# A change to a kernel

A Trainium2 kernel in Tile. Each change is traced through the code before it is run; then its result is given, and at the end why.

## The inputs

From the reference program:

~~~python
kernel_name = 'mk_gnn_resnorm_d1_gnn_r8_718a2d'
~~~

The reference program's inputs, by name, type and shape:

~~~text
x: float32 [6250, 64]
src: int32 [206250]
dst: int32 [206250]
edge_attr_64: float32 [206250, 64]
L0_gnn_Wq: float32 [3, 64, 64]
L0_gnn_bq: float32 [3, 64]
L0_gnn_Wk: float32 [3, 64, 64]
L0_gnn_bk: float32 [3, 64]
L0_gnn_Wv: float32 [3, 64, 64]
L0_gnn_bv: float32 [3, 64]
L0_gnn_We: float32 [3, 64, 64]
L0_gnn_Ws: float32 [3, 64, 64]
L0_gnn_bs: float32 [3, 64]
L0_gnn_ln_gamma: float32 [2, 64]
L0_gnn_ln_beta: float32 [2, 64]
~~~

## The kernel

This version passes the check below. Parts that the changes do not touch are left out, as marked.

~~~python
from contextlib import ExitStack
import concourse.bass as bass
import concourse.tile as tile
from concourse import mybir
from concourse.bass import ds
from concourse.masks import make_identity
from concourse._compat import with_exitstack
F32 = mybir.dt.float32
I32 = mybir.dt.int32
BF16 = mybir.dt.bfloat16
AF = mybir.ActivationFunctionType
ALU = mybir.AluOpType
AX = mybir.AxisListType
ENG = mybir.EngineType
P = 128
D = 64
L = 3
T = 4
CH = T * P
BIG = 1.0e30
M_INIT = -1.0e20
NONE = 1.0e6
EPS = 1e-5
W = 32
BITS = 5
FAR = 2.0**100
GS = 4
LB = 4
FB = 6
KB = 8
PICKS = (1, 2)
LEAD = 4
@with_exitstack
def general_path(
    ctx: ExitStack,
    tc: tile.TileContext,
    x: bass.AP,
# ... lines 38 to 52 left out
):
    nc = tc.nc
    N = out.shape[0]
    NB = x.shape[0] // P
    NC = dst.shape[0]
    GS = 4
    groups = [(g, min(GS, NB - g)) for g in range(0, NB, GS)]
    J = -(-NC * NB // P)
    const = ctx.enter_context(tc.tile_pool(name="const", bufs=1))
    dram = ctx.enter_context(tc.tile_pool(name="dram", bufs=1, space=bass.MemoryType.DRAM))
    state = ctx.enter_context(tc.tile_pool(name="state", bufs=1))
    psum = ctx.enter_context(tc.tile_pool(name="psum", bufs=2, space=bass.MemoryType.PSUM))
    def ps(tag):
        return psum.tile([P, 512], F32, tag=tag, name=f"ps_{tag}")
    ident = const.tile([P, P], F32, name="ident")
    make_identity(nc, ident)
    wcat = const.tile([D, L, 3 * D], F32, name="wcat")
    bcat = const.tile([P, L, 3 * D], F32, name="bcat")
# ... lines 71 to 74 left out
    wq = const.tile([D, L, D], F32, name="wq")
    nc.sync.dma_start(wq, Wq.rearrange("l i o -> i l o"))
    bqT = const.tile([D, L], F32, name="bqT")
    with nc.allow_non_contiguous_dma(reason="three columns"):
        nc.scalar.dma_start(bqT, bq.rearrange("l o -> o l"))
    we = const.tile([D, L, D], F32, name="we")
    nc.sync.dma_start(we, We.rearrange("l i o -> i l o"))
    ev = const.tile([P, L, D], F32, name="ev")
    nc.sync.dma_start(ev[D:P], We.rearrange("l i o -> i l o"))
    eq = const.tile([D, L, P], F32, name="eq")
    pw = ps("a")
    for i in range(L):
        nc.vector.tensor_copy(ev[:D, i, :], ident[:D, :D])
# ... lines 88 to 90 left out
    gb = const.tile([P, L - 1, 2, D], F32, name="gb")
    nc.scalar.dma_start(gb[:, :, 0, :], gamma.partition_broadcast(P))
    nc.scalar.dma_start(gb[:, :, 1, :], beta.partition_broadcast(P))
    eps = const.tile([P, 1], F32, name="eps")
    nc.vector.memset(eps, EPS)
    src_sb = const.tile([P, NC * T], I32, name="src_sb")
    nc.scalar.dma_start(src_sb, src)
    y = state.tile([P, NB, D], F32, name="y")
    nc.sync.dma_start(y, x.rearrange("(b p) d -> p b d", p=P))
    sk = state.tile([P, NB, D], F32, name="sk")
    qq = state.tile([P, NB * P], F32, name="qq")
    acc = state.tile([P, NB * P], F32, name="acc")
    meta = state.tile([P, NB, 3], F32, name="meta")
    pairs = dram.tile([P * J, 2], I32, name="pairs")
    n_pairs = const.tile([1, 1], I32, name="n_pairs")
    with tc.tile_pool(name="plan", bufs=1) as plan:
        NK = -(-NC // P)
        rows = plan.tile([P, NK, CH], I32, name="rows")
        first = plan.tile([P, NK], F32, name="first")
        last = plan.tile([P, NK], F32, name="last")
        nc.vector.memset(first, NONE)
        nc.vector.memset(last, -1.0)
        for k in range(NK):
            n = min(P, NC - k * P)
            nc.sync.dma_start(rows[:n, k, :], dst[k * P : k * P + n, :])
            nc.vector.tensor_reduce(first[:n, k : k + 1], rows[:n, k, :], AX.X, ALU.min)
            nc.vector.tensor_reduce(last[:n, k : k + 1], rows[:n, k, :], AX.X, ALU.max)
        nc.vector.tensor_scalar(first, first, -float(P), None, ALU.add)
        base = plan.tile([P, NB], F32, name="base")
        nc.gpsimd.iota(base, pattern=[[P, NB]], base=0, channel_multiplier=0, allow_small_or_imprecise_dtypes=True)
        chunk = plan.tile([P, NK], F32, name="chunk")
        nc.gpsimd.iota(chunk, pattern=[[P, NK]], base=0, channel_multiplier=1, allow_small_or_imprecise_dtypes=True)
        c_lo = plan.tile([P, NK], F32, name="c_lo")
        nc.vector.tensor_scalar(c_lo, chunk, -NONE, None, ALU.add)
        c_hi = plan.tile([P, NK], F32, name="c_hi")
        nc.vector.tensor_scalar(c_hi, chunk, 1.0, None, ALU.add)
        p_lo, p_hi = ps("a"), ps("s")
        for k in range(NK):
            has = plan.tile([P, NB], F32, tag="has", bufs=2, name="has")
            nc.vector.tensor_scalar(has, base, first[:, k : k + 1], None, ALU.is_gt)
            nc.vector.scalar_tensor_tensor(has, base, last[:, k : k + 1], has, ALU.is_le, ALU.mult)
            for col, p in ((c_lo, p_lo), (c_hi, p_hi)):
                m = plan.tile([P, NB], F32, tag="m", bufs=4, name="m")
                nc.vector.tensor_scalar(m, has, col[:, k : k + 1], None, ALU.mult)
                nc.tensor.transpose(p[:NB, k * P : (k + 1) * P], m, ident)
        span = plan.tile([NB, 3], F32, name="span")
        nc.vector.tensor_reduce(span[:, 0:1], p_lo[:NB, : NK * P], AX.X, ALU.min)
        nc.vector.tensor_scalar(span[:, 0:1], span[:, 0:1], NONE, None, ALU.add)
        nc.vector.tensor_reduce(span[:, 1:2], p_hi[:NB, : NK * P], AX.X, ALU.max)
        nc.vector.tensor_tensor(span[:, 2:3], span[:, 1:2], span[:, 0:1], ALU.subtract)
        nc.vector.tensor_scalar(span[:, 2:3], span[:, 2:3], 0.0, None, ALU.max)
        ones = plan.tile([NB, P], F32, name="ones")
        nc.vector.memset(ones, 1.0)
        spread = plan.tile([NB, 2, P], F32, name="spread")
        nc.vector.tensor_scalar(spread[:, 0, :], ones, span[:, 0:1], None, ALU.mult)
        nc.vector.tensor_scalar(spread[:, 1, :], ones, span[:, 2:3], None, ALU.mult)
        upto = plan.tile([NB, NB], F32, name="upto")
# ... lines 148 to 150 left out
        )
        p_end, p_first = ps("p"), ps("g")
        nc.tensor.matmul(p_end[:, :NB], spread[:, 1, :], upto, start=True, stop=True)
        nc.tensor.matmul(p_first[:, :NB], spread[:, 0, :], ident[:NB, :NB], start=True, stop=True)
        end = plan.tile([P, NB], F32, name="end")
        nc.vector.tensor_copy(end, p_end[:, :NB])
        shift = plan.tile([P, NB], F32, name="shift")
        nc.vector.tensor_copy(shift, p_first[:, :NB])
        step = plan.tile([P, NB], F32, name="step")
        if NB > 1:
            nc.vector.tensor_tensor(shift[:, 1:], shift[:, 1:], end[:, : NB - 1], ALU.subtract)
            nc.vector.tensor_tensor(step[:, : NB - 1], shift[:, 1:], shift[:, : NB - 1], ALU.subtract)
        pair = plan.tile([P, J], F32, name="pair")
        nc.gpsimd.iota(pair, pattern=[[1, J]], base=0, channel_multiplier=J, allow_small_or_imprecise_dtypes=True)
        of_b = plan.tile([P, J], F32, name="of_b")
        nc.vector.memset(of_b, 0.0)
        of_c = plan.tile([P, J], F32, name="of_c")
        nc.vector.tensor_scalar(of_c, pair, shift[:, 0:1], None, ALU.add)
        for b in range(NB - 1):
            past = plan.tile([P, J], F32, tag="past", bufs=2, name="past")
            nc.vector.tensor_scalar(past, pair, end[:, b : b + 1], None, ALU.is_ge)
            nc.vector.tensor_tensor(of_b, of_b, past, ALU.add)
            nc.vector.scalar_tensor_tensor(of_c, past, step[:, b : b + 1], of_c, ALU.mult, ALU.add)
        both = plan.tile([P, J, 2], I32, name="both")
        nc.vector.tensor_copy(both[:, :, 0], of_b)
# ... lines 176 to 187 left out
    def norm(pool, t, i):
        stat = pool.tile([P, NB], F32, tag="stat", name="stat", bufs=2)
        sq = pool.tile([P, NB, D], F32, tag="sq", name="sq", bufs=1)
        nc.vector.tensor_reduce(stat, t, AX.X, ALU.add)
        nc.vector.tensor_scalar(stat, stat, 1.0 / D, None, ALU.mult)
        nc.vector.tensor_tensor(t, t, stat.unsqueeze(2).to_broadcast([P, NB, D]), ALU.subtract)
        nc.scalar.activation(sq, t, AF.Square)
        var = pool.tile([P, NB], F32, tag="stat", name="var", bufs=2)
        nc.vector.tensor_reduce(var, sq, AX.X, ALU.add)
        nc.scalar.activation(var, var, AF.Sqrt, bias=eps, scale=1.0 / D)
        nc.vector.reciprocal(var, var)
        nc.vector.tensor_tensor(t, t, var.unsqueeze(2).to_broadcast([P, NB, D]), ALU.mult)
        if i is not None:
            for k, op in ((0, ALU.mult), (1, ALU.add)):
                nc.vector.tensor_tensor(t, t, gb[:, i, k : k + 1, :].to_broadcast([P, NB, D]), op)
    for layer in range(L):
        table = dram.tile([NB * P, 2 * D], F32, name=f"table{layer}")
        with tc.tile_pool(name=f"node{layer}", bufs=2) as work:
            for g, n in groups:
# ... lines 207 to 209 left out
                xT = work.tile([D, GS * P], F32, name="xT")
# ... lines 211 to 213 left out
                qT = work.tile([D, GS * P], F32, name="qT")
# ... lines 215 to 218 left out
                kv = work.tile([P, GS, 2 * D], F32, name="kv")
# ... lines 220 to 237 left out
        with tc.tile_pool(name=f"ahead{layer}", bufs=1) as ahead, tc.tile_pool(name=f"edge{layer}", bufs=2) as work:
# ... lines 239 to 246 left out
                feat = pipe.intermediate_tile([P, T, 3 * D], F32, name="feat")
# ... lines 248 to 260 left out
            def attend(pipe, iv, loaded):
# ... lines 262 to 269 left out
                cur = work.tile([P, 3], F32, name="cur", bufs=3)
                nc.vector.tensor_copy(cur, meta[:, ds(b, 1), :])
                q = work.tile([P, P], F32, name="q", bufs=3)
# ... lines 273 to 276 left out
                featT = work.tile([P, CH], F32, name="featT")
# ... lines 278 to 280 left out
                score = work.tile([P, CH], F32, name="score")
                nc.vector.tensor_scalar(score, to, cur[:, 0:1], -BIG, ALU.not_equal, ALU.mult)
                new = work.tile([P, 2], F32, name="new", bufs=3)
# ... lines 284 to 293 left out
                neg = work.tile([P, 1], F32, name="neg", bufs=3)
                nc.vector.tensor_scalar(neg, new[:, 0:1], -1.0, None, ALU.mult)
                keep = work.tile([P, 1], F32, name="keep", bufs=3)
                nc.scalar.activation(keep, cur[:, 1:2], AF.Exp, bias=neg)
                total_p = work.tile([P, 1], F32, name="total_p", bufs=3)
                prob = work.tile([P, CH], F32, name="prob")
# ... lines 300 to 303 left out
                probT = work.tile([P, CH], F32, name="probT")
# ... lines 305 to 317 left out
        with tc.tile_pool(name=f"post{layer}", bufs=2) as work:
            inv = work.tile([P, NB], F32, name="inv", bufs=1)
            nc.vector.tensor_scalar(inv, meta[:, :, 2], 1.0e-30, None, ALU.max)
            nc.vector.reciprocal(inv, inv)
            for g, n in groups:
                w = work.tile([P, GS, P], F32, name="w")
# ... lines 324 to 332 left out
                wT = work.tile([P, GS * P], F32, name="wT")
# ... lines 334 to 348 left out
    with tc.tile_pool(name="end", bufs=1) as work:
        x0 = work.tile([P, NB, D], F32, name="x0")
        nc.sync.dma_start(x0, x.rearrange("(b p) d -> p b d", p=P))
        top = work.tile([P, NB], F32, name="top")
        nc.vector.tensor_reduce(top, y, AX.X, ALU.max)
        nc.vector.tensor_tensor(y, y, top.unsqueeze(2).to_broadcast([P, NB, D]), ALU.subtract)
        ex = work.tile([P, NB, D], F32, name="ex")
        nc.scalar.activation(ex, y, AF.Exp)
        lse = work.tile([P, NB], F32, name="lse")
# ... lines 358 to 387 left out
):
    nc = tc.nc
    N = out.shape[0]
    NB = x.shape[0] // P
    NC = dst.shape[0]
    NK = -(-NC // P)
    R = P + 2
# ... lines 395 to 408 left out
    const = ctx.enter_context(tc.tile_pool(name="const", bufs=1))
    dram = ctx.enter_context(tc.tile_pool(name="dram", bufs=1, space=bass.MemoryType.DRAM))
    state = ctx.enter_context(tc.tile_pool(name="state", bufs=1))
    psum = ctx.enter_context(tc.tile_pool(name="psum", bufs=2, space=bass.MemoryType.PSUM))
    inputs = ctx.enter_context(tc.tile_pool(name="inputs", bufs=2))
    picks = ctx.enter_context(tc.tile_pool(name="picks", bufs=2))
    feats = ctx.enter_context(tc.tile_pool(name="feats", bufs=FB))
    tos = ctx.enter_context(tc.tile_pool(name="tos", bufs=3))
    turns = ctx.enter_context(tc.tile_pool(name="turns", bufs=1))
    ahead = ctx.enter_context(tc.tile_pool(name="ahead", bufs=3))
    work = ctx.enter_context(tc.tile_pool(name="work", bufs=2))
    small = ctx.enter_context(tc.tile_pool(name="small", bufs=3))
    nodes = ctx.enter_context(tc.tile_pool(name="nodes", bufs=2))
    def ps(tag):
        return psum.tile([P, 512], F32, tag=tag, name=f"ps_{tag}", bufs={"a": 3, "x": 2}.get(tag, 1))
    xins = [inputs.tile([P, NB, D], F32, name="xin")]
    start = inputs.tile([P, NB, D], F32, name="xin").rearrange("p b d -> p (b d)")
    MOST = max(PICKS)
    def picked(layer, k):
        return PICKS[k % len(PICKS)] if batches[k][1] == LB and (layer or k >= LEAD) else 0
    xts = [x] + [dram.tile([NB * P, D], F32, name=f"x{i}") for i in range(1, L)]
    HEAD = FB * LB * T
    src_a = const.tile([P, HEAD], I32, name="src_a")
    nc.sync.dma_start(src_a, src[:, :HEAD])
    src_b = const.tile([P, NC * T], I32, name="src_b")
    loaded = {}
    def fetch(layer, k):
        c0, m = batches[k]
        feat = feats.tile([P, LB, T, 2 * D], F32, name="feat")
        nc.sync.dma_start(
            feat[:, :m, :, D:].rearrange("p c t d -> p (c t) d"),
            ea[c0 : c0 + m].rearrange("c (t p) d -> p (c t) d", p=P),
        )
        loaded[layer, k] = feat
    def gather(layer, k):
        c0, m = batches[k]
        feat = loaded[layer, k]
        index = src_a if (c0 + m) * T <= HEAD else src_b
        for c in range(m):
            for t in range(T):
                if m == LB and c * T + t >= LB * T - picked(layer, k):
                    continue
                i = (c0 + c) * T + t
                nc.gpsimd.indirect_dma_start(
                    out=feat[:, c, t, :D],
                    out_offset=None,
                    in_=xts[layer][:, :],
                    in_offset=bass.IndirectOffsetOnAxis(ap=index[:, i : i + 1], axis=0),
                )
    ident = const.tile([P, P], F32, name="ident")
    make_identity(nc, ident)
    count = const.tile([P, 1], F32, name="count")
# ... lines 461 to 463 left out
    for k in range(NK):
        n = min(P, NC - k * P)
        nc.sync.dma_start(rows[k][:n, :], dst[k * P : k * P + n, :])
    ke = const.tile([D, 2, L, D], F32, name="ke")
    nc.scalar.dma_start(ke[:, 0], Wk.rearrange("l i o -> i l o"))
    nc.scalar.dma_start(ke[:, 1], We.rearrange("l i o -> i l o"))
    wq = const.tile([D, L, D], F32, name="wq")
    nc.scalar.dma_start(wq, Wq.rearrange("l i o -> i l o"))
    bqT = const.tile([D, L], F32, name="bqT")
    bkT = const.tile([D, L], F32, name="bkT")
# ... lines 474 to 476 left out
    ws = const.tile([D, L, D + 1], F32, name="ws")
    nc.scalar.dma_start(ws[:, :, :D], Ws.rearrange("l i o -> i l o"))
    sb = const.tile([P, L, D + 1], F32, name="sb")
    nc.scalar.dma_start(sb[:, :, :D], bs.partition_broadcast(P))
    def rows_of(g, n):
        y = nodes.tile([P, GS, D], F32, name="xr")[:, :n]
        nc.sync.dma_start(y, x[g * P : (g + n) * P, :].rearrange("(j p) d -> p j d", p=P))
        return y
    def enter(b0, b1):
        nc.sync.dma_start(xins[0][:, b0:b1], x[b0 * P : b1 * P, :].rearrange("(j p) d -> p j d", p=P))
# ... lines 487 to 493 left out
    spans = dram.tile([NK * P, 2], F32, name="spans")
    places = dram.tile([NC, BITS + 1, CH], BF16, name="places")
    base = const.tile([1, NC], I32, name="base")
    ends = turns.tile([1, NC, 2], F32, name="ends")
    span = const.tile([P, NK, 2], F32, name="span")
    tables = [dram.tile([(NB + 1) * P, R], F32, name=f"part{h}") for h in range(2)]
    empty = const.tile([P, R], F32, name="empty")
    qq = dram.tile([P, (NB + 1) * P], F32, name="qq")
    sk = state.tile([P, NB, D + 1], F32, name="sk")
    eps = const.tile([P, 1], F32, name="eps")
    def locate(k):
        n = min(P, NC - k * P)
        place = turns.tile([P, CH], F32, name="place")
        nc.vector.tensor_scalar(place[:n], rows[k][:n], float(N), span[:n, k, 0:1], ALU.min, ALU.subtract)
        bits = turns.tile([P, BITS + 1, CH], BF16, name="bits")
        nc.vector.memset(bits[:, BITS, :], 1.0)
        for b in reversed(range(BITS)):
            nc.vector.tensor_scalar(bits[:n, b, :], place[:n], 2.0**b, None, ALU.is_ge)
            if b:
                nc.vector.scalar_tensor_tensor(place[:n], bits[:n, b, :], -(2.0**b), place[:n], ALU.mult, ALU.add)
            yield
        nc.sync.dma_start(places[k * P : k * P + n], bits[:n])
    own = const.tile([P, 1], F32, name="own")
    nc.vector.tensor_copy(own, count)
    bit = const.tile([P, BITS + 1], F32, name="bit")
    for b in (6, 5) + tuple(reversed(range(BITS))):
        h = bit[:, min(b, BITS) : min(b, BITS) + 1]
        nc.vector.tensor_scalar(h, own, 2.0**b, None, ALU.is_ge)
        nc.vector.scalar_tensor_tensor(own, h, -(2.0**b), own, ALU.mult, ALU.add)
# ... lines 523 to 525 left out
    code = const.tile([P, LB * (BITS + 1)], F32, name="code")
    nc.vector.memset(code, 0.0)
    for j in range(LB):
        nc.vector.tensor_copy(
            code[j * W : (j + 1) * W, j * (BITS + 1) : (j + 1) * (BITS + 1)], bit[j * W : (j + 1) * W, :]
        )
    pc = ps("a")
    nc.tensor.transpose(pc[: LB * (BITS + 1), :P], code, ident)
    codeT = const.tile([LB * (BITS + 1), P], BF16, name="codeT")
    nc.vector.tensor_scalar(codeT, pc[: LB * (BITS + 1), :P], FAR, None, ALU.mult)
    nc.vector.memset(eps, EPS)
    nc.vector.memset(empty, 0.0)
    nc.vector.memset(empty[:, P : P + 1], -M_INIT)
    nc.vector.memset(span, 0.0)
    for k in range(NK):
        n = min(P, NC - k * P)
        nc.vector.tensor_reduce(span[:n, k, 0:1], rows[k][:n, :], AX.X, ALU.min)
        nc.vector.tensor_reduce(span[:n, k, 1:2], rows[k][:n, :], AX.X, ALU.max)
    nc.vector.tensor_scalar(span, span, float(N), None, ALU.min)
    nc.scalar.dma_start(qq[:, NB * P :], empty[:, :P])
    nc.sync.dma_start(spans.rearrange("(k p) two -> p k two", p=P), span)
# ... lines 547 to 549 left out
    eq = const.tile([D, L, P], F32, name="eq")
    def widen(i):
        pw = ps("a")
        for h in range(2):
            nc.tensor.transpose(pw[:D, h * D : (h + 1) * D], ke[:, h, i, :], ident[:D, :D])
        nc.vector.tensor_copy(eq[:, i, :], pw[:D, :P])
        nc.tensor.transpose(pw[:D, P : P + D], wq[:, i, :], ident[:D, :D])
        wqT = turns.tile([D, D], F32, name="wqT")
        nc.vector.tensor_copy(wqT, pw[:D, P : P + D])
        nc.tensor.matmul(pw[:D, P + D : P + D + 1], wqT, bkT[:, i : i + 1], start=True, stop=True)
        nc.tensor.matmul(
            pw[:, P + D + 1 : P + D + 2],
            bqT[:, i : i + 1].to_broadcast([D, P]),
            bkT[:, i : i + 1],
            start=True,
            stop=True,
        )
        nc.vector.tensor_scalar(ws[:, i, D:], pw[:D, P + D : P + D + 1], D**-0.5, None, ALU.mult)
        nc.vector.tensor_scalar(sb[:, i, D:], pw[:, P + D + 1 : P + D + 2], D**-0.5, None, ALU.mult)
    def judge():
        for _ in range(8):
            yield
        first, last = ends[:, :, 0], ends[:, :, 1]
        need = start[0:1, NK * CH : NK * CH + NC]
        nc.vector.memset(need, 0.0)
        for (g, n), c in zip(groups, done):
            if c < NC:
                nc.vector.memset(need[:, c:], float((g + n) * P))
                yield
        have = start[0:1, NK * CH + NC : NK * CH + 2 * NC]
        nc.vector.memset(have, float((GS - 1) * P))
        for k in range(2, len(groups) + 1):
            nodes_ready = (groups[k][0] - 1) * P if k < len(groups) else NB * P
            nc.vector.memset(have[:, 6 + k :], float(nodes_ready))
            yield
        odd = turns.tile([1, 4, NC], BF16, name="odd")
        nc.vector.memset(odd, 0.0)
        nc.vector.tensor_tensor(odd[:, 0, :], last, first, ALU.subtract)
        nc.vector.tensor_scalar(odd[:, 0, :], odd[:, 0, :], float(W), None, ALU.is_ge)
        yield
        if NC > 2:
            nc.vector.tensor_tensor(odd[:, 1, : NC - 2], last[:, : NC - 2], first[:, 2:], ALU.is_ge)
        nc.vector.tensor_tensor(odd[:, 2, :], need, first, ALU.is_gt)
        yield
        nc.vector.tensor_tensor(odd[:, 3, :], first, have, ALU.is_gt)
        worst = turns.tile([1, 1], F32, name="worst")
        nc.vector.tensor_reduce(worst, odd.rearrange("o k c -> o (k c)"), AX.X, ALU.max)
        nc.vector.tensor_copy(irregular, worst)
    ve = const.tile([P, L, D], F32, name="ve")
    bvb = const.tile([P, L, D], F32, name="bvb")
    gb = const.tile([P, L - 1, 2, D], F32, name="gb")
    NT = NC // LB
    NH = -(-NB // KB)
    steps = [P * 2**b for b in range((NB - 1).bit_length())]
    LOW = KB.bit_length() - 1
    assert NT <= P
    keyT = const.tile([NT, MOST * P], F32, name="keyT")
    which = const.tile([P, MOST, NT, KB], BF16, name="which")
    rank = const.tile([P, NH], F32, name="rank")
    nc.gpsimd.iota(rank, pattern=[[P, NH]], base=0, channel_multiplier=1, allow_small_or_imprecise_dtypes=True)
    def keys():
        nc.scalar.dma_start(src_b, src)
        yield
        key = turns.tile([P, MOST, NT], F32, name="key")
        low = turns.tile([P, MOST, NT], F32, name="low")
        h = turns.tile([P, 2, MOST, NT], F32, name="bits_of")
        tiles = src_b[:, : NT * LB * T].rearrange("p (k t) -> p t k", t=LB * T)
        nc.vector.tensor_copy(key, tiles[:, LB * T - MOST :, :])
        nc.vector.memset(low, 0.0)
        for b in reversed(range(len(steps))):
            nc.vector.tensor_scalar(h[:, 0], key, float(steps[b]), None, ALU.is_ge)
            nc.vector.scalar_tensor_tensor(key, h[:, 0], -float(steps[b]), key, ALU.mult, ALU.add)
            if b < LOW:
                nc.vector.scalar_tensor_tensor(low, h[:, 0], 2.0**b, low, ALU.mult, ALU.add)
            elif b == len(steps) - 1:
                nc.vector.tensor_scalar(h[:, 1], h[:, 0], float(steps[b - LOW]), None, ALU.mult)
            else:
                nc.vector.scalar_tensor_tensor(h[:, 1], h[:, 0], float(steps[b - LOW]), h[:, 1], ALU.mult, ALU.add)
            yield
        if len(steps) > LOW:
            nc.vector.tensor_tensor(key, key, h[:, 1], ALU.add)
        for b in range(KB):
            nc.vector.tensor_scalar(which[:, :, :, b], low, float(b), None, ALU.is_equal)
        yield
        pt = ps("p")
        for s in range(MOST):
            nc.tensor.transpose(pt[:NT, s * P : (s + 1) * P], key[:, s, :], ident)
        nc.vector.tensor_copy(keyT, pt[:NT, : MOST * P])
    hots = {}
    def aim(layer, k):
        if k >= len(batches) or not picked(layer, k):
            return
        n = picked(layer, k) * P
        pk = ps("p")[:, :n]
        nc.tensor.matmul(
            pk, ident[:NT, k : k + 1].to_broadcast([NT, P]), keyT[:, MOST * P - n :], start=True, stop=True
        )
        hot = picks.tile([P, NH, MOST * P], F32, name="hot")
        for h in reversed(range(NH)):
            nc.vector.tensor_scalar(hot[:, h, :n], pk, rank[:, h : h + 1], None, ALU.is_equal)
        hots[layer, k] = hot
    def pick(layer, k):
        if k >= len(batches) or not picked(layer, k):
            return
        hot = hots.pop((layer, k))
        n = picked(layer, k)
        for s in range(n):
            px = ps("x").rearrange("p (b d) -> p b d", b=KB)
            for h in range(NH):
                b0, b1 = h * KB, min((h + 1) * KB, NB)
                nc.tensor.matmul(
                    px[:, : b1 - b0, :].rearrange("p b d -> p (b d)"),
# ... lines 662 to 666 left out
                if h == NH // 2:
                    yield
            rows = picks.tile([P, KB, D], F32, name="rows_of_b", bufs=1)
            nc.vector.tensor_tensor(
                rows, px, which[:, MOST - n + s, k, :].unsqueeze(2).to_broadcast([P, KB, D]), ALU.mult
            )
            nc.vector.tensor_reduce(
                loaded[layer, k][:, LB - 1, T - n + s, :D], rows.rearrange("p b d -> p d b"), AX.X, ALU.add
            )
            yield
    def late():
        for g, n in groups + [(NB, 1)]:
            for h in range(2):
                nc.scalar.dma_start(
                    tables[h][g * P : (g + n) * P, :].rearrange("(b p) c -> p b c", p=P),
                    empty.unsqueeze(1).to_broadcast([P, n, R]),
                )
            if g == 0:
# ... lines 685 to 689 left out
            elif g // GS < L:
                widen(g // GS)
            yield
        for k in range(1, NK):
            yield from locate(k)
    def project(layer, g, n, y):
        pt = ps("a")
        for j in range(n):
            nc.tensor.transpose(pt[:D, j * P : (j + 1) * P], y[:, j, :], ident)
        xT = nodes.tile([D, GS * P], F32, name="xT")
        nc.vector.tensor_copy(xT[:, : n * P], pt[:D, : n * P])
        yield
        pq = ps("a")
        nc.tensor.matmul(pq[:D, : n * P], wq[:, layer, :], xT[:, : n * P], start=True, stop=True)
        qT = nodes.tile([D, GS * P], F32, name="qT")
        nc.scalar.activation(qT[:, : n * P], pq[:D, : n * P], AF.Identity, bias=bqT[:, layer : layer + 1])
        pk = ps("g")[:, : n * (D + 1)].rearrange("p (j c) -> p j c", j=n)
        for j in range(n):
            nc.tensor.matmul(pk[:, j, :], xT[:, j * P : (j + 1) * P], ws[:, layer, :], start=True, stop=True)
        pe = ps("p")
        nc.tensor.matmul(pe[:, : n * P], eq[:, layer, :], qT[:, : n * P], start=True, stop=True)
        qs = nodes.tile([P, GS * P], F32, name="qs")
        nc.scalar.activation(qs[:, : n * P], pe[:, : n * P], AF.Copy, scale=D**-0.5)
        nc.sync.dma_start(qq[:, g * P : (g + n) * P], qs[:, : n * P])
        nc.vector.tensor_tensor(
            sk[:, g : g + n, :], pk, sb[:, layer : layer + 1, :].to_broadcast([P, n, D + 1]), ALU.add
        )
    def begin(g, n):
        yield from project(0, g, n, xins[0][:, g : g + n])
    def norm(t, n, i):
        stat = small.tile([P, GS, nc.vector.BN_STATS_DIM], F32, name="stat")
        mv = small.tile([P, GS, nc.vector.BN_AGGR_DIM], F32, name="mv")
        for j in range(n):
            nc.vector.bn_stats(out=stat[:, j, :], in_=t[:, j, :])
        for j in range(n):
            nc.vector.bn_aggr(out=mv[:, j, :], in_=stat[:, j, :])
        dev = small.tile([P, GS], F32, name="dev")[:, :n]
        nc.scalar.activation(dev, mv[:, :n, 1], AF.Sqrt, bias=eps)
        yield
        nc.vector.reciprocal(dev, dev)
        for j in range(n):
            nc.vector.tensor_scalar(
                t[:, j, :], t[:, j, :], mv[:, j, 0:1], dev[:, j : j + 1], ALU.subtract, ALU.mult
            )
        if i is not None:
            for k, op in ((0, ALU.mult), (1, ALU.add)):
                nc.vector.tensor_tensor(t, t, gb[:, i, k : k + 1, :].to_broadcast([P, n, D]), op)
    def finish(layer, g, n):
        at_end = g + n == NB
        both = nodes.tile([P, 2, GS, R], F32, name="both")
        for h in range(2):
            nc.sync.dma_start(
                both[:, h, :n, :], tables[h][g * P : (g + n) * P, :].rearrange("(j p) c -> p j c", p=P)
            )
        xr = rows_of(g, n) if layer == L - 1 else None
        yield
        mm = small.tile([P, 2, GS], F32, name="mm")[:, :, :n]
        qb = sk[:, g : g + n, D].unsqueeze(1).to_broadcast([P, 2, n])
        nc.vector.tensor_tensor(mm, qb, both[:, :, :n, P], ALU.subtract)
        top = small.tile([P, GS], F32, name="top")[:, :n]
        nc.vector.tensor_tensor(top, mm[:, 0], mm[:, 1], ALU.max)
        nc.vector.tensor_tensor(mm, mm, top.unsqueeze(1).to_broadcast([P, 2, n]), ALU.subtract)
        nc.scalar.activation(mm, mm, AF.Exp)
        if at_end and layer < L - 1:
            nc.scalar.preload_act_table(AF.Sqrt)
        yield
        w = nodes.tile([P, 2, GS, P], F32, name="w", bufs=1)
        nc.vector.tensor_tensor(
            w[:, :, :n, :], both[:, :, :n, :P], mm.unsqueeze(3).to_broadcast([P, 2, n, P]), ALU.mult
        )
        nc.vector.tensor_tensor(w[:, 0, :n], w[:, 0, :n], w[:, 1, :n], ALU.add)
        yield
        pt = ps("a")
        for j in range(n):
            nc.tensor.transpose(pt[:, j * P : (j + 1) * P], w[:, 0, j, :], ident)
        wT = nodes.tile([P, GS * P], F32, name="wT")
        nc.scalar.copy(wT[:, : n * P], pt[:, : n * P])
        el = small.tile([P, 2, GS], F32, name="el")[:, :, :n]
        nc.vector.tensor_tensor(el, mm, both[:, :, :n, P + 1], ALU.mult)
        inv = small.tile([P, GS], F32, name="inv")
        has = small.tile([P, GS], F32, name="has")[:, :n]
# ... lines 771 to 774 left out
        vb = nodes.tile([P, GS, D], F32, name="vb")[:, :n]
        nc.vector.tensor_tensor(
            vb,
            bvb[:, layer : layer + 1, :].to_broadcast([P, n, D]),
            has.unsqueeze(2).to_broadcast([P, n, D]),
            ALU.mult,
        )
        nc.vector.tensor_tensor(vb, vb, sk[:, g : g + n, :D], ALU.add)
        yield
        po = ps("g")[:, : n * D].rearrange("p (j d) -> p j d", d=D)
        for j in range(n):
            nc.tensor.matmul(po[:, j, :], wT[:, j * P : (j + 1) * P], ve[:, layer, :], start=True, stop=True)
        if layer < L - 1:
            if g == 0:
                xins.append(inputs.tile([P, NB, D], F32, name="xin"))
            y = xins[layer + 1][:, g : g + n]
        else:
            y = nodes.tile([P, GS, D], F32, name="y")[:, :n]
# ... lines 793 to 797 left out
        if layer < L - 1:
            yield from norm(y, n, layer)
            nc.sync.dma_start(
                xts[layer + 1][g * P : (g + n) * P, :].rearrange("(j p) d -> p j d", p=P), y
            )
            written.add((layer, g))
            yield
            yield from project(layer + 1, g, n, y)
            return
        top = small.tile([P, GS], F32, name="high")[:, :n]
        nc.vector.tensor_reduce(top, y, AX.X, ALU.max)
        nc.vector.tensor_tensor(y, y, top.unsqueeze(2).to_broadcast([P, n, D]), ALU.subtract)
        ex = nodes.tile([P, GS, D], F32, name="ex")[:, :n]
        nc.scalar.activation(ex, y, AF.Exp)
        if at_end:
            nc.scalar.preload_act_table(AF.Ln)
        nc.vector.tensor_tensor(y, y, xr, ALU.add)
        yield
        lse = small.tile([P, GS], F32, name="lse")
        nc.vector.tensor_reduce(lse[:, :n], ex, AX.X, ALU.add)
        nc.scalar.activation(lse[:, :n], lse[:, :n], AF.Ln)
        if at_end:
            nc.scalar.preload_act_table(AF.Sqrt)
        yield
        for j in range(n):
            nc.vector.tensor_scalar(y[:, j, :], y[:, j, :], lse[:, j : j + 1], None, ALU.subtract)
        yield from norm(y, n, None)
        full = min(n, N // P - g)
        if full:
            nc.sync.dma_start(out[g * P : (g + full) * P, :].rearrange("(j p) d -> p j d", p=P), y[:, :full])
        if full < n:
            nc.sync.dma_start(out[(g + full) * P :, :], y[: N - (g + full) * P, full, :])
    active = []
    written = set()
    def advance():
        for g in list(active):
            if next(g, active) is active:
                active.remove(g)
    class Unit:
        def __init__(self, layer, c, m):
            self.layer, self.c, self.m = layer, c, m
            self.b = []
            self.featT = []
            self.q = ahead.tile([P, LB, W], F32, name="q")
            self.to = tos.tile([LB * (BITS + 1), CH], BF16, name="to")
            nc.sync.dma_start(
                self.to[: m * (BITS + 1), :], places[c : c + m].rearrange("c b e -> (c b) e")
            )
        def ask(self, j):
            c = self.c + j
            b = nc.values_load(
                base[0:1, c : c + 1],
                engines=(ENG.SP,),
                min_val=0,
                max_val=NB * P,
                skip_runtime_bounds_check_because="the least of a chunk's nodes, NB*128 at most",
            )
            self.b.append(b)
            nc.sync.dma_start(self.q[:, j, :], qq[:, ds(b, W)])
        def feat(self, j):
            c = self.c + j
            return loaded[self.layer, c // LB][:, c % LB]
        def turn(self, j):
            featT = work.tile([P, CH], F32, name="featT", bufs=LB + 2)
            self.featT.append(featT)
            pt = ps("a")
            for t in range(T):
                nc.tensor.transpose(pt[:, t * P : (t + 1) * P], self.feat(j)[:, t, :], ident)
            nc.scalar.copy(featT, pt)
        def scores(self):
            k, n = self.m * (BITS + 1), self.m * W
            self.p_s = ps("s")
            nc.tensor.matmul(self.p_s[:n], codeT[:k, :n], self.to[:k, :], start=True, stop=False)
            for j in range(self.m):
                nc.tensor.matmul(
                    self.p_s[j * W : (j + 1) * W, :], self.q[:, j, :], self.featT[j], start=False, stop=True
                )
            self.part = work.tile([P, R], F32, name="part", bufs=4)
            top = small.tile([P, 1], F32, name="most")
            nc.vector.tensor_reduce(top[:n], self.p_s[:n], AX.X, ALU.max)
            neg = self.part[:n, P : P + 1]
            nc.vector.tensor_scalar(neg, top[:n], -1.0, -M_INIT, ALU.mult, ALU.min)
            self.prob = work.tile([P, CH], F32, name="prob")
            nc.scalar.activation(
                self.prob[:n], self.p_s[:n], AF.Exp, bias=neg, accum_out=self.part[:n, P + 1 : P + 2]
            )
        def weights(self):
            n = self.m * W
            p_t = ps("p").rearrange("p (t n) -> p t n", t=T)
            for t in range(T):
                nc.tensor.transpose(p_t[:, t, :n], self.prob[:n, t * P : (t + 1) * P], ident[:n, :n])
            self.probT = work.tile([P, T, P], F32, name="probT")
            nc.vector.tensor_copy(self.probT[:, :, :n], p_t[:, :, :n])
        def sums(self):
            p_g = ps("g")
            for t in range(T):
                for j in range(self.m):
                    nc.tensor.matmul(
                        p_g[j * W : (j + 1) * W, :P],
                        self.probT[:, t, j * W : (j + 1) * W],
                        self.feat(j)[:, t, :],
                        start=(t == 0),
                        stop=(t == T - 1),
                    )
            n = self.m * W
            nc.scalar.copy(self.part[:n, :P], p_g[:n, :P])
        def store(self):
            for j, b in enumerate(self.b):
                nc.sync.dma_start(
                    tables[(self.c + j) % 2][ds(b, W), :], self.part[j * W : (j + 1) * W, :]
                )
    widen(0)
    first = begin(*groups[0])
    next(first)
    rest = locate(0)
    next(rest), next(rest)
    next(first, None)
    next(rest), next(rest)
    for _ in first:
        pass
    for _ in rest:
        pass
    nc.vector.tensor_copy(base, ends[:, :, 0])
    active.append(begin(*groups[1]))
    active.append(keys())
    active.append(late())
    active.append(judge())
    advance()
    waiting = [begin(g, n) for g, n in groups[2:]]
    chunks = {}
    NU = len(units)
    CLOSE = NU - 5
    def ask(layer, u):
        if u < NU:
            chunks[layer, u] = Unit(layer, *units[u])
            for j in range(units[u][1]):
                chunks[layer, u].ask(j)
    def room(layer, k):
        if k < len(batches):
            fetch(layer, k)
            gather(layer, k)
        elif layer + 1 < L and k - len(batches) < FB:
            fetch(layer + 1, k - len(batches))
    class Line:
        def __init__(self, layer):
            self.layer = layer
            self.todo = list(zip(done, groups))
            self.scored = self.weighed = self.summed = self.stored = 0
        def sums(self, to):
            for u in range(self.summed, to):
                chunks[self.layer, u].sums()
                if units[u][1] == LB or u == NU - 1:
                    room(self.layer, u + FB if units[u][1] == LB else len(batches) - 1 + FB)
                self.summed = u + 1
        def weights(self, to):
            for u in range(self.weighed, to):
                chunks[self.layer, u].weights()
                self.weighed = u + 1
        def scores(self, to):
            for u in range(self.scored, to):
                chunks[self.layer, u].scores()
                self.scored = u + 1
        def store(self):
            for u in range(self.stored, self.summed):
                chunks[self.layer, u].store()
                self.stored = u + 1
            ended = sum(units[self.stored - 1]) if self.stored else 0
            while self.todo and self.todo[0][0] <= ended:
                active.append(finish(self.layer, *self.todo.pop(0)[1]))
    def step(n=1):
        for _ in range(n):
            if waiting:
                active.append(waiting.pop(0))
            advance()
    ask(0, 0)
    for layer in range(L):
        line = Line(layer)
        if picked(layer, 0):
            assert all((layer - 1, g) in written for g, n in groups)
            aim(layer, 0)
            for _ in pick(layer, 0):
                pass
        aim(layer, 1)
        for u in range(NU - 2):
            close = u >= CLOSE
            this = chunks[layer, u]
            picking = pick(layer, u + 1)
            line.sums(u - 2)
            line.weights(u - 1)
            line.scores(u)
            this.turn(0)
            step(1 + close)
            ask(layer, u + 1)
            next(picking, None)
            aim(layer, u + 2)
            this.turn(1)
            line.store()
            step(1 + close)
            next(picking, None)
            if close:
                line.sums(u - 1)
                line.weights(u)
            this.turn(2)
            line.store()
            step(1 + close)
            next(picking, None)
            next(picking, None)
            if close:
                line.sums(u)
            line.store()
            assert next(picking, None) is None
            this.turn(3)
            step(1 + close)
        ask(layer, NU - 1)
        rest, last = chunks[layer, NU - 2], chunks[layer, NU - 1]
        line.scores(NU - 2)
        if layer + 1 < L:
            ask(layer + 1, 0)
        rest.turn(0)
        line.weights(NU - 2)
        step(2)
        for j in range(1, rest.m):
            rest.turn(j)
        line.sums(NU - 2)
        line.store()
        step(2)
        line.scores(NU - 1)
        line.weights(NU - 1)
        step(2)
        last.turn(0)
        line.scores(NU)
        line.sums(NU - 1)
        line.store()
        line.weights(NU)
        line.sums(NU)
        line.store()
        while active:
            advance()
        if layer + 1 < L:
            assert all((layer, g) in written for g, n in groups)
            for k in range(FB):
                if (layer + 1, k) not in loaded:
                    fetch(layer + 1, k)
                gather(layer + 1, k)
def kernel_body(tc: tile.TileContext, *args):
    nc = tc.nc
    with tc.tile_pool(name="flag", bufs=1) as pool:
        irregular = pool.tile([1, 1], I32, name="irregular")
        with tc.manual_schedule(engines={ENG.PE, ENG.DVE, ENG.Activation, ENG.SP, ENG.Pool}):
            main_path(tc, *args, irregular)
        flag = nc.values_load(irregular[0:1, 0:1], min_val=0, max_val=1, skip_runtime_bounds_check_because="a comparison")
        with tc.If(flag > 0):
            general_path(tc, *args)
_W = ["Wq", "bq", "Wk", "bk", "Wv", "bv", "We", "Ws", "bs", "ln_gamma", "ln_beta"]
def kernel(**inputs):
# ... lines 1053 to 1056 left out
    N, E = x.shape[0], src.shape[0]
    NP, NC = -(-N // P) * P, -(-E // CH)
    EP = NC * CH
# ... lines 1060 to 1071 left out
    args = [nc.dram_tensor(n, a.shape, mybir.dt.from_np(a.dtype), kind="ExternalInput").ap() for n, a in arrays.items()]
    args.append(nc.dram_tensor("out_0", (N, D), F32, kind="ExternalOutput").ap())
# ... lines 1074 to 1078 left out
~~~

## The check

Each version is built for the chip and then run in the instruction-level simulator with its race detector on. The run must end, and the outputs must be finite and agree with the reference within bounds. A version can fail by a data race, a semaphore race, a deadlock, NaN or inf, wrong values, a read of memory that it has not written, or a refusal by the build. The simulator fills memory that was never written with NaN and refuses most reads of bytes that still belong to an earlier tile. Tile gives a tile its slot at its first write; tiles of one tag take their slots in the order in which the code first writes them, while other ready work may be reordered; a deadlock over slots is found when the kernel is built.

## Change 1, to the kernel above

~~~diff
--- before.py
+++ after.py
@@ -28,7 +28,7 @@
 LB = 4
 FB = 6
 KB = 8
-PICKS = (1, 2)
+PICKS = (1,)
 LEAD = 4
 @with_exitstack
 def general_path(
@@ -580,7 +580,7 @@
         nc.vector.memset(have, float((GS - 1) * P))
         for k in range(2, len(groups) + 1):
             nodes_ready = (groups[k][0] - 1) * P if k < len(groups) else NB * P
-            nc.vector.memset(have[:, 6 + k :], float(nodes_ready))
+            nc.vector.memset(have[:, 7 + k :], float(nodes_ready))
             yield
         odd = turns.tile([1, 4, NC], BF16, name="odd")
         nc.vector.memset(odd, 0.0)
@@ -706,14 +706,15 @@
         pk = ps("g")[:, : n * (D + 1)].rearrange("p (j c) -> p j c", j=n)
         for j in range(n):
             nc.tensor.matmul(pk[:, j, :], xT[:, j * P : (j + 1) * P], ws[:, layer, :], start=True, stop=True)
+        nc.vector.tensor_tensor(
+            sk[:, g : g + n, :], pk, sb[:, layer : layer + 1, :].to_broadcast([P, n, D + 1]), ALU.add
+        )
+        yield
         pe = ps("p")
         nc.tensor.matmul(pe[:, : n * P], eq[:, layer, :], qT[:, : n * P], start=True, stop=True)
         qs = nodes.tile([P, GS * P], F32, name="qs")
         nc.scalar.activation(qs[:, : n * P], pe[:, : n * P], AF.Copy, scale=D**-0.5)
         nc.sync.dma_start(qq[:, g * P : (g + n) * P], qs[:, : n * P])
-        nc.vector.tensor_tensor(
-            sk[:, g : g + n, :], pk, sb[:, layer : layer + 1, :].to_broadcast([P, n, D + 1]), ALU.add
-        )
     def begin(g, n):
         yield from project(0, g, n, xins[0][:, g : g + n])
     def norm(t, n, i):
@@ -828,11 +829,13 @@
         if full < n:
             nc.sync.dma_start(out[(g + full) * P :, :], y[: N - (g + full) * P, full, :])
     active = []
+    ending = []
     written = set()
-    def advance():
-        for g in list(active):
-            if next(g, active) is active:
-                active.remove(g)
+    def advance(those=None):
+        those = active if those is None else those
+        for g in list(those):
+            if next(g, those) is those:
+                those.remove(g)
     class Unit:
         def __init__(self, layer, c, m):
             self.layer, self.c, self.m = layer, c, m
@@ -872,14 +875,14 @@
                 nc.tensor.matmul(
                     self.p_s[j * W : (j + 1) * W, :], self.q[:, j, :], self.featT[j], start=False, stop=True
                 )
-            self.part = work.tile([P, R], F32, name="part", bufs=4)
+            self.part = work.tile([P, 2, R], F32, name="part", bufs=4)
             top = small.tile([P, 1], F32, name="most")
             nc.vector.tensor_reduce(top[:n], self.p_s[:n], AX.X, ALU.max)
-            neg = self.part[:n, P : P + 1]
+            neg = self.part[:n, 0, P : P + 1]
             nc.vector.tensor_scalar(neg, top[:n], -1.0, -M_INIT, ALU.mult, ALU.min)
             self.prob = work.tile([P, CH], F32, name="prob")
             nc.scalar.activation(
-                self.prob[:n], self.p_s[:n], AF.Exp, bias=neg, accum_out=self.part[:n, P + 1 : P + 2]
+                self.prob[:n], self.p_s[:n], AF.Exp, bias=neg, accum_out=self.part[:n, 0, P + 1 : P + 2]
             )
         def weights(self):
             n = self.m * W
@@ -888,23 +891,28 @@
                 nc.tensor.transpose(p_t[:, t, :n], self.prob[:n, t * P : (t + 1) * P], ident[:n, :n])
             self.probT = work.tile([P, T, P], F32, name="probT")
             nc.vector.tensor_copy(self.probT[:, :, :n], p_t[:, :, :n])
+            nc.vector.tensor_copy(self.part[:n, 1, P:], self.part[:n, 0, P:])
         def sums(self):
-            p_g = ps("g")
+            p_g = ps("g")[:, : 2 * P].rearrange("p (h c) -> p h c", h=2)
+            n = self.m * W
+            c = self.c % LB
+            batch = loaded[self.layer, self.c // LB]
             for t in range(T):
-                for j in range(self.m):
+                for j in range(0, self.m, 2):
+                    w = min(2, self.m - j)
                     nc.tensor.matmul(
-                        p_g[j * W : (j + 1) * W, :P],
-                        self.probT[:, t, j * W : (j + 1) * W],
-                        self.feat(j)[:, t, :],
+                        p_g[j * W : (j + w) * W, :w, :],
+                        self.probT[:, t, j * W : (j + w) * W],
+                        batch[:, c + j : c + j + w, t, :],
                         start=(t == 0),
                         stop=(t == T - 1),
                     )
-            n = self.m * W
-            nc.scalar.copy(self.part[:n, :P], p_g[:n, :P])
+            w = min(2, self.m)
+            nc.scalar.copy(self.part[:n, :w, :P], p_g[:n, :w, :])
         def store(self):
             for j, b in enumerate(self.b):
                 nc.sync.dma_start(
-                    tables[(self.c + j) % 2][ds(b, W), :], self.part[j * W : (j + 1) * W, :]
+                    tables[(self.c + j) % 2][ds(b, W), :], self.part[j * W : (j + 1) * W, j % 2, :]
                 )
     widen(0)
     first = begin(*groups[0])
@@ -963,12 +971,16 @@
                 self.stored = u + 1
             ended = sum(units[self.stored - 1]) if self.stored else 0
             while self.todo and self.todo[0][0] <= ended:
-                active.append(finish(self.layer, *self.todo.pop(0)[1]))
+                ending.append(finish(self.layer, *self.todo.pop(0)[1]))
     def step(n=1):
         for _ in range(n):
             if waiting:
                 active.append(waiting.pop(0))
             advance()
+    def close_up(n=1):
+        step(n)
+        for _ in range(n):
+            advance(ending)
     ask(0, 0)
     for layer in range(L):
         line = Line(layer)
@@ -986,20 +998,20 @@
             line.weights(u - 1)
             line.scores(u)
             this.turn(0)
-            step(1 + close)
+            close_up(2) if close else close_up()
             ask(layer, u + 1)
             next(picking, None)
             aim(layer, u + 2)
             this.turn(1)
             line.store()
-            step(1 + close)
+            close_up(2) if close else step()
             next(picking, None)
             if close:
                 line.sums(u - 1)
                 line.weights(u)
             this.turn(2)
             line.store()
-            step(1 + close)
+            close_up(2) if close else step()
             next(picking, None)
             next(picking, None)
             if close:
@@ -1007,7 +1019,7 @@
             line.store()
             assert next(picking, None) is None
             this.turn(3)
-            step(1 + close)
+            close_up(2) if close else step()
         ask(layer, NU - 1)
         rest, last = chunks[layer, NU - 2], chunks[layer, NU - 1]
         line.scores(NU - 2)
@@ -1015,15 +1027,15 @@
             ask(layer + 1, 0)
         rest.turn(0)
         line.weights(NU - 2)
-        step(2)
+        close_up(2)
         for j in range(1, rest.m):
             rest.turn(j)
         line.sums(NU - 2)
         line.store()
-        step(2)
+        close_up(2)
         line.scores(NU - 1)
         line.weights(NU - 1)
-        step(2)
+        close_up(2)
         last.turn(0)
         line.scores(NU)
         line.sums(NU - 1)
@@ -1031,8 +1043,8 @@
         line.weights(NU)
         line.sums(NU)
         line.store()
-        while active:
-            advance()
+        while active or ending:
+            close_up()
         if layer + 1 < L:
             assert all((layer, g) in written for g, n in groups)
             for k in range(FB):
~~~

### Trace

1. The diff, hunk by hunk.
- `PICKS = (1,)`: `MOST` becomes 1. `keyT`, `which`, `key`, `low`, `h` and `hot` shrink, and `picked` returns 0 or 1.
- `have[:, 7 + k :]`: the regularity test in `judge`.
- `project`: the `sk` add moves up, and a new `yield` comes before `pe`. This touches `qT`, `qs`, `qq` and PSUM tags g and p.
- `ending`, `advance(those)`, `close_up`: `finish` generators get their own list, advanced once per unit outside the close region.
- `part` is [P, 2, R]. `neg` and `accum_out` go to half 0, and `weights` copies two columns to half 1.
- `sums`: one matmul serves two chunks, with output [64, 2, 128]. The evacuation covers `:w` halves, and `store` takes half `j % 2`.

2. Do the picks stay consistent with the gathers? `gather` skips `c * T + t >= 16 - 1`, which is slot 15 alone (c=3, t=3). `pick` with n=1, s=0 writes `[:, LB - 1, T - n + s, :D]`, also c=3, t=3. `keys` takes `tiles[:, 15:, :]`, shape [P, 1, NT], and transposes one block into `pt[:NT, 0:128]`. `aim` reads `keyT[:, 0:128]`, and `which[:, 0, k, :]` is the only plane. `pick` yields once at `h == NH // 2` and once at the end. Four `next` calls precede `assert next(picking, None) is None`, and two yields fit. Some of the matmul's operand lines are left out. Every printed index agrees.

3. Is `qq` written before `ask` reads it, now that `project` needs three `next` calls? In layer 0, `begin(groups[1])` gets one call from the early `advance()` and further calls at steps 1 and 2. Group k (k≥2) is appended at step k-1 and completes at step k+1. `ask(0, u+1)` comes after 4u+1 steps, so chunks 4..7 are asked after 1 step, 8..11 after 5, 12..15 after 9. The initial `have` is 384, so chunks 0..8 read columns up to 416, within group 0. Group 0 is drained by `for _ in first`, with the split start `next(first)`, `next(first, None)` merely leaving one more call to that loop.

4. At index 7+k, `have` admits nodes of groups up to k-1. Chunk c therefore needs group c-8, complete at step c-7. The worst chunk is c%4=3, asked after c-6 steps. Chunk 11 needs group 3 at step 4 and is asked after 5. Chunk 15 needs group 7 at step 8 and is asked after 9. Could the tighter limit reject good inputs? The span test keeps chunks under W=32 nodes, so chunk 8 starts near 256 at most, under 384. A rejection would only select `general_path` anyway.

5. Slots across the new yield. `qT` is written in call 2 and read by `pe` in call 3. In one `advance`, begin(k-1) runs call 3 before begin(k) runs call 2, and `nodes` has two buffers. `xT` is dead after call 2. `pk` in bank tag g is now read by the `sk` add before the yield, so the single g buffer is not held across it. `pe` and its ScalarE read share one section.

6. Does the slower `ending` list hold slots too long? A non-final `finish` has nine calls: load, mm, w, wT/vb, po and the norm start, norm end with its DMA, then three of `project`. `w` has one buffer, written in call 3 and read by the transpose in call 4. Two finishes must not be at the same call. A full group is 512 nodes, and a chunk spans under 32, so groups finish about 16 or more chunks apart, four units, hence four calls outside the close region. `both` lives through calls 1 to 4; the second finish after it starts eight units later. A short last group can start nearer, but the close region gives eight calls per unit, as before. The `done` list is left out; its values are taken to follow the spans that `judge` checks.

7. Is the next layer's first `ask` still behind group 0's `project`? `ask(layer + 1, 0)` comes after the loop. Units NU-5 to NU-3 alone give 24 calls to `ending`, against nine needed. Later asks come after `while active or ending: close_up()`, and the `written` assertions follow that drain. A later `finish` writes `qq` later, which cannot overtake this layer's reads of it. `sk` is read in calls 2 and 4 and overwritten by the same generator in call 8. `xins[1]` is first written in call 5, later than before.

8. The paired matmul with m=4. At j=0 the output is `p_g[0:64, :2, :]`, lhsT has 64 columns and rhs is `batch[:, c:c+2, t, :]`, shape [128, 2, 128]. At j=2 the output is partitions 64..127. N is 256 fp32, 1 KiB, inside one bank. The two accumulation groups lie in disjoint quadrants. The Trainium skill's PSUM page states that first_mm clears only the bank and the quadrants written, so the interleaved groups stand apart. Rows j*32.. hold chunk j's product in half j%2, exactly what `store` selects. The cross products are finite, since both chunks' features and probabilities are written.

9. `part` half 1. `weights` copies columns 128..129 from half 0 after `scores` wrote them, and `sums` writes columns 0..127 of both halves. Column 129 comes from ScalarE's `accum_out` and is read by VectorE; Tile orders that, `weights(u)` always following `scores(u)`. `store` for odd j reads all 130 columns, all written. Growth is 4*520 = 2080 bytes, offset by smaller `hot`, `keyT` and `which`.

10. The tail units. `last.turn(0)` is the only turn of the last unit, so its m is 1: w=1, output `p_g[0:32, :1, :]`, copy `:1`, store half 0. The second-last has `rest.m` between 1 and 4. For 1, 2 or 4 the copy matches what was written. For m=3, j=2 has w=1 and writes `p_g[64:96, :1, :]`, while `w = min(2, self.m)` makes the copy read `p_g[:96, :2, :]`. Rows 64..95 of half 1 would then be unwritten in this tile, a refused read. Can m be 3? The `room` condition suggests that the last batch is split into m-1 and 1, so m=3 would arise when NC is a multiple of 4. The `units` lines are left out, so this stays conditional.

11. Does the split batch index correctly? `c = self.c % LB` with self.c at offset 2 and m=1 gives `batch[:, 2:3]`, inside the tile. `room` frees the batch only after the last unit's `sums`.

12. Weighing. Readiness of `qq`, generator slots, pick counts and the pair layout all close. The riskiest new access is the evacuation `p_g[:n, :w, :]`. It is closed for m=4 and 2 by the pair matmuls writing both halves, for m=1 by the copy taking only `:1`, and open only for a unit of three chunks, which no printed line shows to exist. The forecast is a pass, with that read as the leading alternative.

Verdict before the run: it passes the check (chance of passing: 77 in 100).

### Result

The version passed the check. It also gave the right result on a Trainium2 chip.

## Why change 1 passed

A near version deadlocked:

~~~text
DeadlockException: Deadlock detected!
Tile feat_1099 (needed by I-1103, InstDMACopy from kernel.py::452) is waiting for a slot of tag 'feat' (without tag= or offset=, a tile's tag is its name) of pool 'feats' (bufs=6); all of that tag's slots are held by feat_132, feat_182, feat_233, feat_283, feat_333, feat_380.
Tile ps_g_1089 (needed by I-1090, InstMatmult from kernel.py::903) is waiting for a slot of tag 'g' of pool 'psum' (bufs=1); all of that tag's slots are held by ps_g_1086.
If the tiles on a line above must be live at the same time, raise bufs= for their tag or give some of them another tag.
  line 1086, in kernel: with tile.TileContext(nc) as tc:
~~~

From that version to this one:

~~~diff
--- before.py
+++ after.py
@@ -707,4 +707,7 @@
         for j in range(n):
             nc.tensor.matmul(pk[:, j, :], xT[:, j * P : (j + 1) * P], ws[:, layer, :], start=True, stop=True)
+        nc.vector.tensor_tensor(
+            sk[:, g : g + n, :], pk, sb[:, layer : layer + 1, :].to_broadcast([P, n, D + 1]), ALU.add
+        )
         yield
         pe = ps("p")
@@ -713,7 +716,4 @@
         nc.scalar.activation(qs[:, : n * P], pe[:, : n * P], AF.Copy, scale=D**-0.5)
         nc.sync.dma_start(qq[:, g * P : (g + n) * P], qs[:, : n * P])
-        nc.vector.tensor_tensor(
-            sk[:, g : g + n, :], pk, sb[:, layer : layer + 1, :].to_broadcast([P, n, D + 1]), ALU.add
-        )
     def begin(g, n):
         yield from project(0, g, n, xins[0][:, g : g + n])
~~~

The fragile place is the new `yield` in `project`. The `pk` tile comes from `ps("g")`, and tag g has one buffer. `line.sums` takes the same tag for `p_g`, and other generators do too, so they can run between two calls of `project`. In this version the last reader of `pk`, the `tensor_tensor` into `sk`, stands before the `yield`. All uses of the slot are therefore in the code ahead of the next g tile.

The near version differs only there: its add came after the `yield`. Its message shows `ps_g_1089`, needed by a matmul at `kernel.py::903`, waiting for a slot held by `ps_g_1086`. Counted from the hunk header, that line is the paired matmul in `sums`. The holder is likely a `pk`, though the message does not name its code. Under `manual_schedule` the add then stood behind later work. DVE work ahead of it, such as the copy into `probT`, likely waited on PE instructions behind the blocked matmul.

The `feat_1099` line likely follows from this: `room` fetches after `sums`, and a blocked `sums` keeps the old `feat` slots. The rule comes from the message and the code: with one slot under `manual_schedule`, the last read of a tile must not stand behind work that waits for the write of the tag's next tile.

The trace in hindsight. The forecast was right. Step 5 decided it: the add now precedes the yield, "so the single g buffer is not held across it". It did not name `line.sums` as the rival user of tag g, and step 12 ranked the evacuation `p_g[:n, :w, :]` as riskier.

The nine calls of `finish`, the asks after 4u+1 steps, the 24 calls in the last three loop units and the 2080 bytes all recount.

Step 10's doubt about a three-chunk unit rested on the left-out `units` lines. The passing version still has that code, and the run met no refused read, so such a unit likely does not occur at these inputs. Other sizes are not run. Steps 2 and 6 also leaned on left-out lines; the pass bears them out for this input only.

To carry over. When a `yield` is added inside a generator under `manual_schedule`, list each tile of a one-buffer tag that is live across it, and check that its last read is issued before any other code can write that tag's next tile.
